# A change to a kernel

A Trainium2 kernel in raw Bass. Each change is traced through the code before it is run; then its result is given, and at the end why.

## The inputs

From the reference program:

~~~python
kernel_name = 'mk_cond_resid_d2_seqx_r8_f7ff6c'
~~~

The reference program's inputs, by name, type and shape:

~~~text
x: float32 [128, 32, 512]
itok_B_78_3631: int32 [128]
itok_B_2_6: int32 [128]
L0_cond_log_dt: float32 [32]
L0_cond_C: float32 [32, 64, 2]
L0_cond_log_A_real: float32 [32, 64]
L0_cond_A_imag: float32 [32, 64]
L0_cond_D: float32 [32]
L1_cond_W_gate: float32 [1376, 512]
L1_cond_W_up: float32 [1376, 512]
L1_cond_W_down: float32 [512, 1376]
L1_cond_A_gate: float32 [1, 16, 16, 512]
L1_cond_B_gate: float32 [1, 16, 1376, 16]
L1_cond_A_up: float32 [1, 16, 16, 512]
L1_cond_B_up: float32 [1, 16, 1376, 16]
L1_cond_A_down: float32 [1, 16, 16, 1376]
L1_cond_B_down: float32 [1, 16, 512, 16]
~~~

## The kernel

This version passes the check below. Parts that the changes do not touch are left out, as marked.

~~~python
from contextlib import ExitStack
import concourse.bass as bass
from concourse import mybir
F32 = mybir.dt.float32
F16 = mybir.dt.float16
I32 = mybir.dt.int32
ALU = mybir.AluOpType
ACT = mybir.ActivationFunctionType
P = 128
NB, NH, NL = 128, 32, 512
NST = 64
FF = 1376
R = 16
NAD = 16
KL = NL // P
FT = (FF + P - 1) // P
FLAST = FF - (FT - 1) * P
FH0 = 6 * P
FH1 = FF - FH0
FHS = [FH0, FH1]
CA, CC = 16, 32
KROW = NL + P
NW = 2 * KL * FF + FT * NL
WD0 = 2 * KL * FF
WCH = NW // NH
TB = 8
NT = NB // TB
TOK = TB * NH
Q = TOK // P
assert NW % NH == 0
S_X, S_W, S_T, S_ACT, S_T2 = 8.0, 256.0, 4.0, 4.0, 2.0
G_SCALE = S_X * S_W
O_SCALE = S_ACT * S_W
assert S_T * S_W == 0.5 * G_SCALE and S_T2 * S_W == 0.5 * O_SCALE
TWO_PI = 6.283185307179586
PI_HI, PI_MID = 6.28125, 0.0019350051879882812
PI_LO = TWO_PI - PI_HI - PI_MID
LN2 = 0.6931471805599453
LN2_HI = 0.693145751953125
LN2_LO = LN2 - LN2_HI
MAGIC = 12582912.0
EXP_C = [1 / 5040, 1 / 720, 1 / 120, 1 / 24, 1 / 6, 0.5, 1.0, 1.0]
NLA = 2 * KL * R * NAD // 2
LPARTS = [("A", h, NLA) for h in range(2)]
LPARTS += [("B", (blk, gu), FF) for blk in range(2) for gu in range(2)]
LPARTS += [("Ad", g, 4 * FT * R) for g in range(4)]
LPARTS += [("Bd", blk, NL) for blk in range(2)]
NLO = sum(n for _, _, n in LPARTS)
def build(nc, xt, wall, lora, ldt, lar, aim, cst, dvec, length, adapter, out):
    ctx = ExitStack()
    with ctx:
        def sb(name, shape, dt):
            return ctx.enter_context(nc.sbuf_tensor(name, shape, dt))
        def sem(name):
            return ctx.enter_context(nc.semaphore(name))
        krev = nc.dram_tensor("krev", [NH, KROW], F32, kind="Internal").ap()
        a_scr = nc.dram_tensor("a_scr", [NAD, P, 2, 2 * KL * R], F16, kind="Internal").ap()
        b_scr = nc.dram_tensor("b_scr", [NAD, 3, R, 2, FF], F16, kind="Internal").ap()
        ad_scr = nc.dram_tensor("ad_scr", [NAD, P, 2, FT * R], F16, kind="Internal").ap()
        bd_scr = nc.dram_tensor("bd_scr", [NAD, 2, R, 2, NL], F16, kind="Internal").ap()
# ... lines 61 to 63 left out
        up_lora = sb("up_lora", [P, 4 * 2 * FF], F16)
        lora_in = [up_lora[:, 4 * FF * i:4 * FF * i + 2 * FF].bitcast(F32) for i in range(2)]
        lora_hi = [up_lora[:, 4 * FF * i + 2 * FF:4 * FF * i + 3 * FF] for i in range(2)]
        lora_lo = [up_lora[:, 4 * FF * i + 3 * FF:4 * FF * i + 4 * FF] for i in range(2)]
        b_half = [up_lora[:, 0:8 * FH0].rearrange("p (j g f) -> p j g f", j=4, g=2),
                  up_lora[:, 8 * FH0:8 * FF].rearrange("p (j g f) -> p j g f", j=4, g=2)]
        a_buf = sb("a_buf", [P, TB, 2, KL, 2 * R], F16)
        ad_buf = sb("ad_buf", [P, TB, 2, FT, R], F16)
        bd_buf = sb("bd_buf", [P, Q, 2, NL], F16)
        xstage = sb("xstage", [P, 2, 2, KL, TB, NH], F16)
        wring = sb("wring", [P, 4, WCH], F32)
        act_hl = sb("act_hl", [P, FT, 2, TOK], F16)
# ... lines 76 to 82 left out
        mask = sg[:].rearrange("p a n -> p (a n)").rearrange("p (k b) -> p k b", k=KL)
# ... lines 84 to 86 left out
        tt = sb("tt", [P, Q * 2, 2, 3 * R], F16)
        t2 = sb("t2", [P, Q, P], F16)
        t2a = sb("t2a", [P, Q, P], F16)
        ident = sb("ident", [P, P], F16)
        ident_x = sb("ident_x", [P, P], F16)
        pair_sel = sb("pair_sel", [P, 2], F32)
        half_pi = sb("half_pi", [P, 1], F32)
        wf = [w_hi[:, :].bitcast(F32), w_lo[:, :].bitcast(F32)]
        NE = CA + CC + 1
        NX = NH * NE
        def tmp(i, n0, shape):
            n = 1
            for s in shape:
                n *= s
            v = wf[i][:, n0:n0 + n]
            if len(shape) == 2:
                v = v.rearrange("p (a b) -> p a b", a=shape[0])
            return v
        theta = tmp(0, 0, [NH, NE])
        turns = tmp(0, NX, [NH, NE])
        sin_t = tmp(0, 2 * NX, [NH, NE])
        cos_t = tmp(0, 3 * NX, [NH, NE])
        mag_t = tmp(0, 4 * NX, [NH, NE])
        tab1 = tmp(1, 0, [NH, NE])
        tab2 = tmp(1, NX, [NH, NE])
        g1 = tmp(1, 2 * NX, [NH, CA])
        g2 = tmp(1, 2 * NX + NH * CA, [NH, CA])
        drow = tmp(1, 2 * NX + 2 * NH * CA, [NH, CC])
        ksb = tmp(1, 2 * NX + 2 * NH * CA + NH * CC, [NH, CC])
        at1 = 2 * NX + 2 * NH * CA + 2 * NH * CC
        lags = wf[1][:, at1:at1 + NE]
        ioti = wf[1][:, at1 + 64:at1 + 64 + KL * NB]
        leni = wf[1][:, at1 + 64 + KL * NB:at1 + 64 + KL * NB + NB].bitcast(I32)
        lenf = wf[1][:, at1 + 64 + KL * NB + NB:at1 + 64 + KL * NB + 2 * NB]
# ... lines 121 to 123 left out
        dval = wf[1][0:1, at1 + P + CA:at1 + P + CA + NH]
        small0 = at1 + P + CA + NH
        s0 = [0]
        def col(n=NH):
            s0[0] += n
            assert small0 + s0[0] <= NW // 2
            return wf[1][:, small0 + s0[0] - n:small0 + s0[0]]
        ex_in, ex_k, ex_r, ex_p, ex_o = [col(2 * NH) for _ in range(5)]
        a_im, c_re, c_im, a_re, d_re, d_im, e_re, e_im, w_re, w_im, den, ct_re, ct_im, u1, u2, coef_p, coef_q = \
            [col() for _ in range(17)]
        ps = ctx.enter_context(nc.psum_tensor("ps", [P, 8, 512], F32))
        s_par = sem("s_par")
        s_x = sem("s_x")
        s_pool = sem("s_pool")
        s_v = sem("s_v")
        s_a = sem("s_a")
# ... lines 140 to 142 left out
        HB = 4
# ... lines 144 to 150 left out
        s_wl = sem("s_wl")
        s_li = [sem(f"s_li{i}") for i in range(2)]
        s_lc = sem("s_lc")
        s_lo = [sem(f"s_lo{i}") for i in range(2)]
        s_ga = sem("s_ga")
        s_gb = [sem(f"s_gb{i}") for i in range(2)]
        s_gad = sem("s_gad")
# ... lines 158 to 163 left out
        s_tm = sem("s_tm")
# ... lines 165 to 180 left out
        def wait(eng, s, v):
            if not isinstance(v, int) or v > 0:
                eng.wait_ge(s, v)
        block = ctx.enter_context(nc.Block())
        NPAR = 11
        N_STORE = {"A": 2, "B": 3, "Ad": 2, "Bd": 4}
        STORES = []
        for i, (kind, _, _) in enumerate(LPARTS):
            STORES.append((STORES[i - 2] if i >= 2 else 0) + N_STORE[kind])
        V_STEP = {}
        V_KSB = [0]
        def vector_part_a(dve, v):
            n = [0]
            def step(ins, name=None):
                n[0] += 1
                ins.then_inc(s_v, 1)
                dve.wait_ge(s_v, n[0])
                if name:
                    V_STEP[name] = n[0]
            def exp_poly(x, k, r, p, o):
                step(v.tensor_scalar(k, x, 1 / LN2, -125.0, ALU.mult, ALU.max))
                step(v.tensor_scalar(k, k, 126.0, MAGIC, ALU.min, ALU.add))
                step(v.tensor_scalar(k, k, MAGIC, None, ALU.subtract))
                step(v.scalar_tensor_tensor(r, k, -LN2_HI, x, ALU.mult, ALU.add))
                step(v.scalar_tensor_tensor(r, k, -LN2_LO, r, ALU.mult, ALU.add))
                step(v.tensor_scalar(p, r, EXP_C[0], None, ALU.mult))
                for c in EXP_C[1:-1]:
                    step(v.scalar_tensor_tensor(p, p, c, r, ALU.add, ALU.mult))
                step(v.tensor_scalar(o.bitcast(I32), k, 127.0, 8388608.0, ALU.add, ALU.mult))
                step(v.scalar_tensor_tensor(o, p, 1.0, o, ALU.add, ALU.mult))
            def bc(x, m):
                return x.unsqueeze(2).to_broadcast([x.shape[0], NH, m])
            dve.wait_ge(s_par, 16 * NPAR)
            dve.wait_ge(s_pool, 12)
            step(v.tensor_copy(lenf, leni))
            step(v.tensor_tensor(mask, lenf.unsqueeze(1).to_broadcast([P, KL, NB]),
                                 ioti.rearrange("p (k b) -> p k b", k=KL), ALU.is_gt))
            step(v.memset(drow[0:1], 0.0))
            step(v.tensor_copy(drow[0:1, :, CC - 1], dval))
            step(v.memset(tt[:], 0.0))
            step(v.memset(pair_sel[:], 0.0))
            for b in range(4):
                step(v.memset(pair_sel[32 * b:32 * b + 32, b % 2:b % 2 + 1], 1.0))
            step(v.memset(t2[:], 0.0))
            exp_poly(ex_in, ex_k, ex_r, ex_p, ex_o)
            dt = ex_o[:, 0:NH]
            step(v.tensor_tensor(d_im, a_im, dt, ALU.mult))
            lagb = lags.unsqueeze(1).to_broadcast([P, NH, NE])
            step(v.tensor_tensor(theta, bc(d_im, NE), lagb, ALU.mult))
            step(v.tensor_scalar(turns, theta, 1 / TWO_PI, MAGIC, ALU.mult, ALU.add))
            step(v.tensor_scalar(turns, turns, MAGIC, None, ALU.subtract))
            for c in (PI_HI, PI_MID, PI_LO):
                step(v.scalar_tensor_tensor(theta, turns, -c, theta, ALU.mult, ALU.add))
            step(v.tensor_scalar(theta, theta, 3.1415925, -3.1415925, ALU.min, ALU.max), "theta")
            step(v.scalar_tensor_tensor(turns, theta, -1.0, theta, ALU.mult, ALU.max), "abs_theta")
            step(v.tensor_scalar(a_re, ex_o[:, NH:2 * NH], -1.0, None, ALU.mult))
            step(v.tensor_tensor(d_re, a_re, dt, ALU.mult))
            step(v.tensor_tensor(mag_t, bc(d_re, NE), lagb, ALU.mult), "mag")
            exp_poly(d_re, ex_k[:, 0:NH], ex_r[:, 0:NH], ex_p[:, 0:NH], ex_o[:, 0:NH])
            dve.wait_ge(s_a, 3)
            last = NE - 1
            step(v.tensor_tensor(e_re, ex_o[:, 0:NH], cos_t[:, :, last], ALU.mult))
            step(v.tensor_tensor(e_im, ex_o[:, 0:NH], sin_t[:, :, last], ALU.mult))
            step(v.tensor_scalar(e_re, e_re, 1.0, None, ALU.subtract))
            step(v.tensor_tensor(u1, a_re, a_re, ALU.mult))
            step(v.tensor_tensor(u2, a_im, a_im, ALU.mult))
            step(v.tensor_tensor(u1, u1, u2, ALU.add))
            step(v.reciprocal(den, u1))
            step(v.tensor_tensor(u1, e_re, a_re, ALU.mult))
            step(v.tensor_tensor(u2, e_im, a_im, ALU.mult))
            step(v.tensor_tensor(u1, u1, u2, ALU.add))
            step(v.tensor_tensor(w_re, u1, den, ALU.mult))
# ... lines 253 to 264 left out
            step(v.tensor_scalar(coef_p[low], ct_im[low], -2.0, None, ALU.mult))
            step(v.tensor_scalar(coef_q[top], ct_im[top], -2.0, None, ALU.mult))
            step(v.tensor_scalar(coef_q[low], ct_re[low], -2.0, None, ALU.mult))
            step(v.tensor_tensor(tab1, mag_t, sin_t, ALU.mult))
            step(v.tensor_tensor(tab2, mag_t, cos_t, ALU.mult))
            step(v.tensor_tensor(g1, bc(coef_p, CA), tab2[:, :, 0:CA], ALU.mult))
            step(v.tensor_tensor(g2, bc(coef_q, CA), tab1[:, :, 0:CA], ALU.mult))
            step(v.tensor_tensor(g1, g1, g2, ALU.add))
            step(v.tensor_copy(tab1[top, :, CA:CA + CC], tab2[top, :, CA:CA + CC]), "factors")
            dve.wait_ge(s_k, 1)
            step(v.tensor_copy(ksb[0:CA].rearrange("p h c -> p (h c)"),
                               ps[0:CA, 4:6, :].rearrange("p a n -> p (a n)")))
# ... lines 277 to 281 left out
            def head(h, j):
                dve.wait_ge(s_y, h + 1)
                v.tensor_tensor(ym[:, j % 2, :], ps[:, j % 2, :], mask.rearrange("p k b -> p (k b)"),
                                ALU.mult).then_inc(s_ym, 1)
                dve.wait_ge(s_wh, h + 1)
                v.scalar_tensor_tensor(w_lo[:, bass.ds(h * WCH, WCH)], wring[:, j, :], S_W,
                                       w_hi[:, bass.ds(h * WCH, WCH)], ALU.mult, ALU.subtract).then_inc(s_wl, 1)
                xs = x1[:, :, bass.ds(h, 1), :].rearrange("p k a b -> p k (a b)")
                dve.wait_ge(s_ym, h + 1)
                v.tensor_tensor(xs, xs, ym[:, j % 2, :].rearrange("p (k b) -> p k b", k=KL),
                                ALU.add).then_inc(s_x1, 1)
# ... lines 293 to 356 left out
            def tile(t, par, first, last):
                for m in range(FT):
                    block_act(t, par, m)
                    if m == 0 and not first:
                        lora_down(t - 1)
                    if m == 1 and not first:
                        down_turned(t - 1)
                    if m == 2 and not first:
                        evacuate(t - 1)
                    if m == 3 and not last:
                        stage_lo(t + 1, 1 - par)
                    if m == 6 and not last:
                        lora_pairs(t + 1)
# ... lines 370 to 379 left out
        @block.scalar
        def _(act):
            s = nc.scalar
            act.wait_ge(s_v, V_STEP["theta"])
            s.activation(sin_t, theta, ACT.Sin).then_inc(s_a, 1)
            act.wait_ge(s_v, V_STEP["abs_theta"])
            s.activation(cos_t, turns, ACT.Sin, bias=half_pi[:, 0:1], scale=-1.0).then_inc(s_a, 1)
            act.wait_ge(s_v, V_STEP["mag"])
            s.activation(mag_t, mag_t, ACT.Exp).then_inc(s_a, 1)
            def head(g, j, first):
                h = g * HB + j
                act.wait_ge(s_s[j], 16 * (g + 1))
                if not first:
                    act.wait_ge(s_y, h - 1)
                s.activation(toep[:, j % 2, :], s_ring[:, j, ::-1], ACT.Copy).then_inc(s_r, 1)
                act.wait_ge(s_w[j], 16 * (g + 1))
                s.activation(w_hi[:, bass.ds(h * WCH, WCH)], wring[:, j, :], ACT.Copy, scale=S_W).then_inc(s_wh, 1)
# ... lines 397 to 430 left out
            def tile(t, par, first, last):
                for m in range(FT):
                    block_act(t, par, m)
                    if m == 2 and not first:
                        evacuate(t - 1)
                    if m == 3 and not last:
                        stage_hi(t + 1, 1 - par)
                    if m == 8 and not last:
                        pairs_turned(t + 1, 1 - par)
# ... lines 440 to 447 left out
        @block.tensor
        def _(pe):
            mm = nc.tensor.matmul
            pe.wait_ge(s_v, V_STEP["factors"])
            for i in range(2):
                mm(ps[0:CA, 4 + i, :], onehot, drow[0:1].rearrange("p h c -> p (h c)")[:, 512 * i:512 * i + 512],
                   start=True, stop=False, skip_group_check=True)
            for h in range(NH):
                c0 = CC * (h % 16)
                last = mm(ps[0:CA, 4 + h // 16, c0:c0 + CC], g1[:, h, :], tab1[:, h, CA:CA + CC],
                          start=False, stop=True, skip_group_check=True)
            last.then_inc(s_k, 1)
            def head(h, j, first):
                pe.wait_ge(s_r, h + 1)
                if not first:
                    pe.wait_ge(s_ym, h - 1)
                for lk in range(KL):
                    for mk in range(lk + 1):
                        last = mm(ps[:, j % 2, lk * P:(lk + 1) * P], toep[:, j % 2, (lk - mk) * P:(lk - mk + 1) * P],
                                  x1[:, mk, bass.ds(h, 1), :].rearrange("p a b -> p (a b)"),
                                  start=(mk == 0), stop=(mk == lk))
                last.then_inc(s_y, 1)
# ... lines 470 to 489 left out
            def turn_pairs(t):
                pe.wait_ge(s_tt, (t + 1) * 2)
                wait(pe, s_t2a, t - 1)
                for g in range(2):
                    for q in range(Q):
                        last = nc.tensor.transpose(ps[0:3 * 2 * R, 6, (g * Q + q) * 64:(g * Q + q) * 64 + 64].bitcast(F16),
                                                   tt[:, q * 2 + g].rearrange("p j n -> p (j n)"), ident[:])
                last.then_inc(s_tp, 1)
            def gate_up(t, par, m):
                n = t * FT + m
                turn = (par + m) % 2
                f = min(P, FF - m * P)
                wait(pe, s_af, n - 1)
                if m == 0:
                    pe.wait_ge(s_tm, t + 1)
                if m * P == 0:
                    pe.wait_ge(s_gb[0], 16 * TB * (t + 1))
                if m * P == FH0:
                    pe.wait_ge(s_gb[1], 16 * TB * (t + 1))
                half = 1 if m * P >= FH0 else 0
                fo = m * P - half * FH0
                for g in range(2):
# ... lines 512 to 515 left out
                            w = (w_hi, w_lo)[we]
                            mm(o, w[:, c0:c0 + f], xstage[:, par, xe, k].rearrange("p b h -> p (b h)"),
                               start=(k == 0 and we == 0 and xe == 0), stop=False)
                    for j in range(4):
                        last = mm(ps[0:f, turn, g * TOK + 64 * j:g * TOK + 64 * j + 64],
                                  b_half[half][0:3 * 2 * R, j, g, fo:fo + f],
                                  t_mov[0:3 * 2 * R, par, g, j // 2, 64 * (j % 2):64 * (j % 2) + 64],
# ... lines 523 to 547 left out
            def finish(t, par):
                pe.wait_ge(s_t2a, t + 1)
                pe.wait_ge(s_gbd, 16 * TB * (t + 1))
                for q in range(Q):
                    for e in range(2):
                        mm(ps[:, 2 + q, :], t2a[:, q, :], bd_buf[:, q, e, :], start=False, stop=False)
                    for k in range(KL):
                        for e in range(2):
                            last = mm(ps[:, 2 + q, k * P:(k + 1) * P], xstage[:, par, e, k, 4 * q:4 * q + 4, :].rearrange("p b h -> p (b h)"),
                                      ident_x[:], start=False, stop=(k == KL - 1 and e == 1))
                last.then_inc(s_acc, 1)
            def tile(t, par, first, last):
                for m in range(FT):
                    gate_up(t, par, m)
                    if not first:
                        if m == 0:
                            down(t - 1, FT - 1)
                        if m == 1:
                            turn_down(t - 1)
                        if m == 2:
                            finish(t - 1, 1 - par)
                    if m == 6 and not last:
                        lora_a(t + 1, 1 - par)
                    if m == 8 and not last:
                        turn_pairs(t + 1)
                    for d in DOWN_AT.get(m, ()):
                        down(t, d)
            DOWN_AT = {4: (0, 1, 2), 5: (3, 4), 6: (5,), 7: (6,), 8: (7,), 9: (8,), 10: (9,)}
            lora_a(0, 0)
            turn_pairs(0)
            tile(0, 0, True, False)
            with pe.Fori(0, (NT - 2) // 2) as g:
                tile(g * 2 + 1, 1, False, False)
# ... lines 581 to 584 left out
            finish(NT - 1, 1)
        @block.sync
        def _(sp):
            sp.dma_start(ex_in[:, 0:NH], ldt.partition_broadcast(P)).then_inc(s_par, 16)
            for i in range(2):
                h = slice(NST * i, NST * (i + 1))
                sp.dma_start(ex_in[h, NH:2 * NH], lar).then_inc(s_par, 16)
                sp.dma_start(a_im[h, :], aim).then_inc(s_par, 16)
                sp.dma_start(c_re[h, :], cst[0]).then_inc(s_par, 16)
                sp.dma_start(c_im[h, :], cst[1]).then_inc(s_par, 16)
            sp.dma_start(leni, length.partition_broadcast(P)).then_inc(s_par, 16)
            sp.dma_start(dval, dvec.unsqueeze(0)).then_inc(s_par, 16)
            for g in range(NH // HB):
                sp.dma_start(x1[:, :, g * HB:(g + 1) * HB, :],
                             xt[:, g].rearrange("p k (h b) -> p k h b", h=HB)).then_inc(s_x, 16)
            sp.wait_ge(s_pool, 1)
            sp.dma_start(krev[:, NL:KROW], zrow).then_inc(s_kd, 16)
            sp.wait_ge(s_v, V_KSB[0])
# ... lines 603 to 611 left out
            def strip(h):
                return bass.AP(krev.tensor, h * KROW, [[1, P], [1, NL]])
            for j in range(HB):
                head_loads(j, j, True)
            with sp.Fori(1, NH // HB) as g:
                for j in range(HB):
                    head_loads(g * HB + j, j, False)
            for i in range(2):
                sp.wait_ge(s_lo[i], 16 * STORES[len(LPARTS) - 2 + i])
            def indices(t):
                return [sp.value_load(adapter[:, bass.ds(t * TB + j, 1)], min_val=0, max_val=NAD - 1)
                        for j in range(TB)]
            def fetch_a(t):
                idx = indices(t)
                wait(sp, s_ta, t)
                for j, a in enumerate(idx):
                    sp.dma_start(a_buf[:, j].rearrange("p e k n -> p e (k n)"),
                                 a_scr[bass.ds(a, 1)].squeeze(0)).then_inc(s_ga, 16)
            def fetch_rest(t, prev):
                idx = indices(t)
                for half in range(2):
                    if prev:
                        sp.wait_ge(s_gu, (t - 1) * FT + (FH0 // P if half == 0 else FT))
                    f0 = FH0 * half
                    for j, a in enumerate(idx):
                        r0 = 3 * R * (j % 2)
                        sp.dma_start(b_half[half][r0:r0 + 3 * R, j // 2],
                                     b_scr[bass.ds(a, 1), :, :, :, f0:f0 + FHS[half]]
                                     .rearrange("a e r g f -> (a e r) g f")).then_inc(s_gb[half], 16)
                if prev:
                    sp.wait_ge(s_d, t * FT)
                for j, a in enumerate(idx):
                    sp.dma_start(ad_buf[:, j].rearrange("p e k n -> p e (k n)"),
                                 ad_scr[bass.ds(a, 1)].squeeze(0)).then_inc(s_gad, 16)
                if prev:
                    sp.wait_ge(s_acc, t)
                for j, a in enumerate(idx):
                    r0 = 2 * R * (j % 4)
                    sp.dma_start(bd_buf[r0:r0 + 2 * R, j // 4],
                                 bd_scr[bass.ds(a, 1)].rearrange("a e r g f -> (a e r) g f")).then_inc(s_gbd, 16)
            def store(t):
                sp.wait_ge(s_ev0, t + 1)
                sp.wait_ge(s_ev1, t + 1)
                sp.dma_start(out[bass.ds(t * TOK, TOK), :].rearrange("(q p) n -> p q n", q=Q), out_sb[:])\
                    .then_inc(s_out, 16)
            fetch_a(0)
            fetch_rest(0, False)
            fetch_a(1)
            fetch_rest(1, True)
            with sp.Fori(2, NT) as t:
                store(t - 2)
                fetch_a(t)
                fetch_rest(t, True)
            store(NT - 2)
            store(NT - 1)
            sp.wait_ge(s_out, 16 * NT)
        @block.gpsimd
        def _(pool):
            g = nc.gpsimd
            g.memset(zrow, 0.0).then_inc(s_pool, 1)
            g.iota(lags[:, 0:CA], [[-CC, CA]], base=CC * (CA - 1), channel_multiplier=0,
                   allow_small_or_imprecise_dtypes=True).then_inc(s_pool, 1)
            g.iota(lags[:, CA:CA + CC], [[-1, CC]], base=CC - 1, channel_multiplier=0,
                   allow_small_or_imprecise_dtypes=True).then_inc(s_pool, 1)
            g.memset(lags[:, CA + CC:NE], 1.0).then_inc(s_pool, 1)
            g.iota(ioti.rearrange("p (k b) -> p k b", k=KL), [[P, KL], [0, NB]], base=0, channel_multiplier=1,
                   allow_small_or_imprecise_dtypes=True).then_inc(s_pool, 1)
            g.memset(onehot, 0.0).then_inc(s_pool, 1)
            g.memset(ident[:], 0.0).then_inc(s_pool, 1)
            g.memset(ident_x[:], 0.0).then_inc(s_pool, 1)
            pool.wait_ge(s_pool, 8)
            g.memset(onehot[:, CA - 1:CA], 1.0).then_inc(s_pool, 1)
            for m, v in ((ident, 1.0), (ident_x, O_SCALE / S_X)):
                g.affine_select(out=m[:], in_=m[:], compare_op=ALU.not_equal, fill=v, base=0,
                                pattern=[[-1, P]], channel_multiplier=1).then_inc(s_pool, 1)
            g.memset(half_pi[:], TWO_PI / 4).then_inc(s_pool, 1)
            off = [sum(n for _, _, n in LPARTS[:i]) for i in range(len(LPARTS))]
            def load(i):
                if i >= 2:
                    pool.wait_ge(s_lc, 3 * (i - 1))
                n = LPARTS[i][2]
                pool.dma_start(lora_in[i % 2][:, 0:n], lora[:, off[i]:off[i] + n]).then_inc(s_li[i % 2], 16)
            load(0)
            load(1)
            for i, (kind, part, n) in enumerate(LPARTS):
                v, hi, lo = lora_in[i % 2][:, 0:n], lora_hi[i % 2][:, 0:n], lora_lo[i % 2][:, 0:n]
                pool.wait_ge(s_li[i % 2], 16 * (i // 2 + 1))
                g.tensor_scalar(v, v, S_W, None, ALU.mult).then_inc(s_lc, 1)
                if i >= 2:
                    pool.wait_ge(s_lo[i % 2], 16 * STORES[i - 2])
                pool.wait_ge(s_lc, 3 * i + 1)
                g.tensor_copy(hi, v).then_inc(s_lc, 1)
                pool.wait_ge(s_lc, 3 * i + 2)
                g.tensor_tensor(lo, v, hi, ALU.subtract).then_inc(s_lc, 1)
                if i + 2 < len(LPARTS):
                    load(i + 2)
                pool.wait_ge(s_lc, 3 * i + 3)
                if kind == "A":
                    a0 = part * (NAD // 2)
                    for e, src in enumerate((hi, lo)):
                        pool.dma_start(a_scr[a0:a0 + NAD // 2, :, e, :].rearrange("a p n -> p a n"),
                                       src.rearrange("p (a n) -> p a n", a=NAD // 2)).then_inc(s_lo[i % 2], 16)
                elif kind == "B":
                    blk, gu = part
                    for e, src in enumerate((hi, hi, lo)):
                        for_a = b_scr[8 * blk:8 * blk + 8, e, :, gu, :]
                        pool.dma_start(for_a, src).then_inc(s_lo[i % 2], 16)
                elif kind == "Ad":
                    for e, src in enumerate((hi, lo)):
                        pool.dma_start(ad_scr[4 * part:4 * part + 4, :, e, :].rearrange("a p n -> p a n"),
                                       src.rearrange("p (a n) -> p a n", a=4)).then_inc(s_lo[i % 2], 16)
                else:
                    for d in range(2):
                        for e, src in enumerate((hi, lo)):
                            pool.dma_start(bd_scr[8 * part:8 * part + 8, d, :, e, :], src).then_inc(s_lo[i % 2], 16)
def kernel(x, itok_B_78_3631, itok_B_2_6, L0_cond_log_dt, L0_cond_C, L0_cond_log_A_real, L0_cond_A_imag, L0_cond_D,
           L1_cond_W_gate, L1_cond_W_up, L1_cond_W_down, L1_cond_A_gate, L1_cond_B_gate, L1_cond_A_up,
           L1_cond_B_up, L1_cond_A_down, L1_cond_B_down):
# ... lines 730 to 732 left out
    def arr(a):
        return np.asarray(a)
    xt = arr(x).transpose(2, 1, 0).reshape(KL, P, NH // 4, 4 * NB).transpose(1, 2, 0, 3)
    wall = np.zeros((P, NW), np.float32)
# ... lines 737 to 749 left out
    parts += [ad[:, g] for g in range(4)]
    bd = arr(L1_cond_B_down)[0].transpose(0, 2, 1).reshape(NAD * R, NL)
    parts += [bd[:P], bd[P:]]
    ins = {
        "xt": xt, "wall": wall, "lora": np.concatenate(parts, axis=1),
        "ldt": arr(L0_cond_log_dt), "lar": arr(L0_cond_log_A_real).T, "aim": arr(L0_cond_A_imag).T,
        "cst": arr(L0_cond_C).transpose(2, 1, 0), "dvec": arr(L0_cond_D),
        "length": arr(itok_B_78_3631), "adapter": arr(itok_B_2_6).reshape(1, NB),
    }
    nc = bacc.Bacc("TRN2", target_bir_lowering=False, num_devices=1)
    arrays, aps = {}, {}
    for name, a in ins.items():
        a = np.ascontiguousarray(a)
        arrays[name] = a
        aps[name] = nc.dram_tensor(name, a.shape, mybir.dt.from_np(a.dtype), kind="ExternalInput").ap()
    y = nc.dram_tensor("y", (NB * NH, NL), F32, kind="ExternalOutput").ap()
    build(nc, out=y, **aps)
# ... lines 767 to 769 left out
~~~

## The check

Each version is built for the chip and then run in the instruction-level simulator with its race detector on. The run must end, and the outputs must be finite and agree with the reference within bounds. A version can fail by a data race, a semaphore race, a deadlock, NaN or inf, wrong values, a read of memory that it has not written, or a refusal by the build. The simulator fills memory that was never written with NaN and refuses most reads of bytes that still belong to an earlier tile.

## Change 1, to the kernel above

~~~diff
--- before.py
+++ after.py
@@ -33,8 +33,8 @@
 O_SCALE = S_ACT * S_W
 assert S_T * S_W == 0.5 * G_SCALE and S_T2 * S_W == 0.5 * O_SCALE
 TWO_PI = 6.283185307179586
-PI_HI, PI_MID = 6.28125, 0.0019350051879882812
-PI_LO = TWO_PI - PI_HI - PI_MID
+PI_HI = 6.28125
+PI_LO = TWO_PI - PI_HI
 LN2 = 0.6931471805599453
 LN2_HI = 0.693145751953125
 LN2_LO = LN2 - LN2_HI
@@ -46,7 +46,7 @@
 LPARTS += [("Ad", g, 4 * FT * R) for g in range(4)]
 LPARTS += [("Bd", blk, NL) for blk in range(2)]
 NLO = sum(n for _, _, n in LPARTS)
-def build(nc, xt, wall, lora, ldt, lar, aim, cst, dvec, length, adapter, out):
+def build(nc, xt, wall, lora, par, dvec, length, adapter, out):
     ctx = ExitStack()
     with ctx:
         def sb(name, shape, dt):
@@ -69,7 +69,8 @@
                   up_lora[:, 8 * FH0:8 * FF].rearrange("p (j g f) -> p j g f", j=4, g=2)]
         a_buf = sb("a_buf", [P, TB, 2, KL, 2 * R], F16)
         ad_buf = sb("ad_buf", [P, TB, 2, FT, R], F16)
-        bd_buf = sb("bd_buf", [P, Q, 2, NL], F16)
+        down_lora = sb("down_lora", [P, 2 * FT * R * TB], F16)
+        bd_buf = down_lora[:, 0:Q * 2 * NL].rearrange("p (q e n) -> p q e n", q=Q, e=2)
         xstage = sb("xstage", [P, 2, 2, KL, TB, NH], F16)
         wring = sb("wring", [P, 4, WCH], F32)
         act_hl = sb("act_hl", [P, FT, 2, TOK], F16)
@@ -91,6 +92,7 @@
         ident_x = sb("ident_x", [P, P], F16)
         pair_sel = sb("pair_sel", [P, 2], F32)
         half_pi = sb("half_pi", [P, 1], F32)
+        adapter_sb = sb("adapter_sb", [1, NB], I32)
         wf = [w_hi[:, :].bitcast(F32), w_lo[:, :].bitcast(F32)]
         NE = CA + CC + 1
         NX = NH * NE
@@ -107,8 +109,9 @@
         sin_t = tmp(0, 2 * NX, [NH, NE])
         cos_t = tmp(0, 3 * NX, [NH, NE])
         mag_t = tmp(0, 4 * NX, [NH, NE])
-        tab1 = tmp(1, 0, [NH, NE])
-        tab2 = tmp(1, NX, [NH, NE])
+        FAC1, STEP, FAC2 = slice(0, CA), CA, slice(CA + 1, NE)
+        abs_t = tmp(1, 0, [NH, NE])
+        fac2 = tmp(1, NX, [NH, CC])
         g1 = tmp(1, 2 * NX, [NH, CA])
         g2 = tmp(1, 2 * NX + NH * CA, [NH, CA])
         drow = tmp(1, 2 * NX + 2 * NH * CA, [NH, CC])
@@ -128,9 +131,12 @@
             s0[0] += n
             assert small0 + s0[0] <= NW // 2
             return wf[1][:, small0 + s0[0] - n:small0 + s0[0]]
-        ex_in, ex_k, ex_r, ex_p, ex_o = [col(2 * NH) for _ in range(5)]
-        a_im, c_re, c_im, a_re, d_re, d_im, e_re, e_im, w_re, w_im, den, ct_re, ct_im, u1, u2, coef_p, coef_q = \
-            [col() for _ in range(17)]
+        params = col(5 * NH)
+        ex_in = params[:, 0:2 * NH]
+        a_im, c_re, c_im = [params[:, i * NH:(i + 1) * NH] for i in (2, 3, 4)]
+        ex_k, ex_r, ex_p, ex_o = [col(2 * NH) for _ in range(4)]
+        a_re, d_re, d_im, e_re, e_im, w_re, w_im, den, ct_re, ct_im, u1, u2, coef_p, coef_q = \
+            [col() for _ in range(14)]
         ps = ctx.enter_context(nc.psum_tensor("ps", [P, 8, 512], F32))
         s_par = sem("s_par")
         s_x = sem("s_x")
@@ -151,6 +157,9 @@
         s_wl = sem("s_wl")
         s_li = [sem(f"s_li{i}") for i in range(2)]
         s_lc = sem("s_lc")
+        s_lh = sem("s_lh")
+        s_mag = sem("s_mag")
+        s_lo2 = [sem(f"s_lo2{i}") for i in range(2)]
         s_lo = [sem(f"s_lo{i}") for i in range(2)]
         s_ga = sem("s_ga")
         s_gb = [sem(f"s_gb{i}") for i in range(2)]
@@ -182,11 +191,26 @@
             if not isinstance(v, int) or v > 0:
                 eng.wait_ge(s, v)
         block = ctx.enter_context(nc.Block())
-        NPAR = 11
+        NPAR = 4
         N_STORE = {"A": 2, "B": 3, "Ad": 2, "Bd": 4}
-        STORES = []
+        N_FIRST = sum(kind in ("A", "B") for kind, _, _ in LPARTS)
+        STORES, LC = [], []
         for i, (kind, _, _) in enumerate(LPARTS):
-            STORES.append((STORES[i - 2] if i >= 2 else 0) + N_STORE[kind])
+            STORES.append((STORES[i - 2] if i >= 2 and i != N_FIRST and i != N_FIRST + 1 else 0) + N_STORE[kind])
+            LC.append((LC[-1] if i else 0) + (1 if i < N_FIRST else 3))
+        OFF = [sum(n for _, _, n in LPARTS[:i]) for i in range(len(LPARTS))]
+        def store_sem(i):
+            return (s_lo if i < N_FIRST else s_lo2)[i % 2]
+        def piece(i):
+            n = LPARTS[i][2]
+            if i >= N_FIRST:
+                flat = down_lora[:, :] if i % 2 else ad_buf[:].rearrange("p b e k r -> p (b e k r)")
+                return flat[:, 0:2 * n].bitcast(F32), flat[:, 2 * n:3 * n], flat[:, 3 * n:4 * n]
+            return lora_in[i % 2][:, 0:n], lora_hi[i % 2][:, 0:n], lora_lo[i % 2][:, 0:n]
+        def load_piece(pool, i):
+            if i >= 2:
+                pool.wait_ge(s_lc, LC[i - 2])
+            pool.dma_start(piece(i)[0], lora[:, OFF[i]:OFF[i] + LPARTS[i][2]]).then_inc(s_li[i % 2], 16)
         V_STEP = {}
         V_KSB = [0]
         def vector_part_a(dve, v):
@@ -211,41 +235,29 @@
             def bc(x, m):
                 return x.unsqueeze(2).to_broadcast([x.shape[0], NH, m])
             dve.wait_ge(s_par, 16 * NPAR)
-            dve.wait_ge(s_pool, 12)
-            step(v.tensor_copy(lenf, leni))
-            step(v.tensor_tensor(mask, lenf.unsqueeze(1).to_broadcast([P, KL, NB]),
-                                 ioti.rearrange("p (k b) -> p k b", k=KL), ALU.is_gt))
-            step(v.memset(drow[0:1], 0.0))
-            step(v.tensor_copy(drow[0:1, :, CC - 1], dval))
-            step(v.memset(tt[:], 0.0))
-            step(v.memset(pair_sel[:], 0.0))
-            for b in range(4):
-                step(v.memset(pair_sel[32 * b:32 * b + 32, b % 2:b % 2 + 1], 1.0))
-            step(v.memset(t2[:], 0.0))
             exp_poly(ex_in, ex_k, ex_r, ex_p, ex_o)
             dt = ex_o[:, 0:NH]
+            step(v.tensor_scalar(a_re, ex_o[:, NH:2 * NH], -1.0, None, ALU.mult))
+            step(v.tensor_tensor(d_re, a_re, dt, ALU.mult), "d_re")
             step(v.tensor_tensor(d_im, a_im, dt, ALU.mult))
+            dve.wait_ge(s_pool, 14)
             lagb = lags.unsqueeze(1).to_broadcast([P, NH, NE])
             step(v.tensor_tensor(theta, bc(d_im, NE), lagb, ALU.mult))
             step(v.tensor_scalar(turns, theta, 1 / TWO_PI, MAGIC, ALU.mult, ALU.add))
             step(v.tensor_scalar(turns, turns, MAGIC, None, ALU.subtract))
-            for c in (PI_HI, PI_MID, PI_LO):
-                step(v.scalar_tensor_tensor(theta, turns, -c, theta, ALU.mult, ALU.add))
+            step(v.scalar_tensor_tensor(theta, turns, -PI_HI, theta, ALU.mult, ALU.add))
+            step(v.scalar_tensor_tensor(theta, turns, -PI_LO, theta, ALU.mult, ALU.add))
             step(v.tensor_scalar(theta, theta, 3.1415925, -3.1415925, ALU.min, ALU.max), "theta")
-            step(v.scalar_tensor_tensor(turns, theta, -1.0, theta, ALU.mult, ALU.max), "abs_theta")
-            step(v.tensor_scalar(a_re, ex_o[:, NH:2 * NH], -1.0, None, ALU.mult))
-            step(v.tensor_tensor(d_re, a_re, dt, ALU.mult))
-            step(v.tensor_tensor(mag_t, bc(d_re, NE), lagb, ALU.mult), "mag")
-            exp_poly(d_re, ex_k[:, 0:NH], ex_r[:, 0:NH], ex_p[:, 0:NH], ex_o[:, 0:NH])
-            dve.wait_ge(s_a, 3)
-            last = NE - 1
-            step(v.tensor_tensor(e_re, ex_o[:, 0:NH], cos_t[:, :, last], ALU.mult))
-            step(v.tensor_tensor(e_im, ex_o[:, 0:NH], sin_t[:, :, last], ALU.mult))
-            step(v.tensor_scalar(e_re, e_re, 1.0, None, ALU.subtract))
+            step(v.scalar_tensor_tensor(abs_t, theta, -1.0, theta, ALU.mult, ALU.max), "abs_theta")
             step(v.tensor_tensor(u1, a_re, a_re, ALU.mult))
             step(v.tensor_tensor(u2, a_im, a_im, ALU.mult))
             step(v.tensor_tensor(u1, u1, u2, ALU.add))
             step(v.reciprocal(den, u1))
+            exp_poly(d_re, ex_k[:, 0:NH], ex_r[:, 0:NH], ex_p[:, 0:NH], ex_o[:, 0:NH])
+            dve.wait_ge(s_a, 4)
+            step(v.tensor_tensor(e_re, ex_o[:, 0:NH], cos_t[:, :, STEP], ALU.mult))
+            step(v.tensor_tensor(e_im, ex_o[:, 0:NH], sin_t[:, :, STEP], ALU.mult))
+            step(v.tensor_scalar(e_re, e_re, 1.0, None, ALU.subtract))
             step(v.tensor_tensor(u1, e_re, a_re, ALU.mult))
             step(v.tensor_tensor(u2, e_im, a_im, ALU.mult))
             step(v.tensor_tensor(u1, u1, u2, ALU.add))
@@ -265,12 +277,19 @@
             step(v.tensor_scalar(coef_p[low], ct_im[low], -2.0, None, ALU.mult))
             step(v.tensor_scalar(coef_q[top], ct_im[top], -2.0, None, ALU.mult))
             step(v.tensor_scalar(coef_q[low], ct_re[low], -2.0, None, ALU.mult))
-            step(v.tensor_tensor(tab1, mag_t, sin_t, ALU.mult))
-            step(v.tensor_tensor(tab2, mag_t, cos_t, ALU.mult))
-            step(v.tensor_tensor(g1, bc(coef_p, CA), tab2[:, :, 0:CA], ALU.mult))
-            step(v.tensor_tensor(g2, bc(coef_q, CA), tab1[:, :, 0:CA], ALU.mult))
+            step(v.tensor_tensor(g1, bc(coef_p, CA), cos_t[:, :, FAC1], ALU.mult))
+            step(v.tensor_tensor(g2, bc(coef_q, CA), sin_t[:, :, FAC1], ALU.mult))
             step(v.tensor_tensor(g1, g1, g2, ALU.add))
-            step(v.tensor_copy(tab1[top, :, CA:CA + CC], tab2[top, :, CA:CA + CC]), "factors")
+            step(v.tensor_tensor(g1, g1, mag_t[:, :, FAC1], ALU.mult))
+            dve.wait_ge(s_a, 5)
+            step(v.tensor_tensor(fac2, mag_t[:, :, FAC2], sin_t[:, :, FAC2], ALU.mult), "factors")
+            step(v.tensor_copy(drow[0:1, :, CC - 1], dval), "drow")
+            step(v.tensor_copy(lenf, leni))
+            step(v.tensor_tensor(mask, lenf.unsqueeze(1).to_broadcast([P, KL, NB]),
+                                 ioti.rearrange("p (k b) -> p k b", k=KL), ALU.is_gt))
+            step(v.memset(pair_sel[:], 0.0))
+            for b in range(4):
+                step(v.memset(pair_sel[32 * b:32 * b + 32, b % 2:b % 2 + 1], 1.0))
             dve.wait_ge(s_k, 1)
             step(v.tensor_copy(ksb[0:CA].rearrange("p h c -> p (h c)"),
                                ps[0:CA, 4:6, :].rearrange("p a n -> p (a n)")))
@@ -380,12 +399,28 @@
         @block.scalar
         def _(act):
             s = nc.scalar
+            def split_piece(i):
+                v, hi, _ = piece(i)
+                act.wait_ge(s_li[i % 2], 16 * (i // 2 + 1))
+                if i >= 2:
+                    act.wait_ge(store_sem(i - 2), 16 * STORES[i - 2])
+                s.activation(hi, v, ACT.Copy, scale=S_W).then_inc(s_lh, 1)
+                act.wait_ge(s_lh, 2 * i + 1)
+                s.activation(v, v, ACT.Copy, scale=S_W).then_inc(s_lh, 1)
+            top, low = slice(0, NST), slice(NST, 2 * NST)
+            act.wait_ge(s_mag, 1)
+            s.activation(mag_t, mag_t, ACT.Exp).then_inc(s_a, 1)
+            split_piece(0)
             act.wait_ge(s_v, V_STEP["theta"])
-            s.activation(sin_t, theta, ACT.Sin).then_inc(s_a, 1)
+            s.activation(sin_t[:, :, 0:CA + 1], theta[:, :, 0:CA + 1], ACT.Sin).then_inc(s_a, 1)
+            s.activation(sin_t[low, :, FAC2], theta[low, :, FAC2], ACT.Sin).then_inc(s_a, 1)
             act.wait_ge(s_v, V_STEP["abs_theta"])
-            s.activation(cos_t, turns, ACT.Sin, bias=half_pi[:, 0:1], scale=-1.0).then_inc(s_a, 1)
-            act.wait_ge(s_v, V_STEP["mag"])
-            s.activation(mag_t, mag_t, ACT.Exp).then_inc(s_a, 1)
+            s.activation(cos_t[:, :, 0:CA + 1], abs_t[:, :, 0:CA + 1], ACT.Sin, bias=half_pi[:, 0:1],
+                         scale=-1.0).then_inc(s_a, 1)
+            s.activation(sin_t[top, :, FAC2], abs_t[top, :, FAC2], ACT.Sin, bias=half_pi[top, 0:1],
+                         scale=-1.0).then_inc(s_a, 1)
+            for i in range(1, N_FIRST):
+                split_piece(i)
             def head(g, j, first):
                 h = g * HB + j
                 act.wait_ge(s_s[j], 16 * (g + 1))
@@ -448,13 +483,13 @@
         @block.tensor
         def _(pe):
             mm = nc.tensor.matmul
-            pe.wait_ge(s_v, V_STEP["factors"])
+            pe.wait_ge(s_v, V_STEP["drow"])
             for i in range(2):
                 mm(ps[0:CA, 4 + i, :], onehot, drow[0:1].rearrange("p h c -> p (h c)")[:, 512 * i:512 * i + 512],
                    start=True, stop=False, skip_group_check=True)
             for h in range(NH):
                 c0 = CC * (h % 16)
-                last = mm(ps[0:CA, 4 + h // 16, c0:c0 + CC], g1[:, h, :], tab1[:, h, CA:CA + CC],
+                last = mm(ps[0:CA, 4 + h // 16, c0:c0 + CC], g1[:, h, :], fac2[:, h, :],
                           start=False, stop=True, skip_group_check=True)
             last.then_inc(s_k, 1)
             def head(h, j, first):
@@ -495,13 +530,11 @@
                         last = nc.tensor.transpose(ps[0:3 * 2 * R, 6, (g * Q + q) * 64:(g * Q + q) * 64 + 64].bitcast(F16),
                                                    tt[:, q * 2 + g].rearrange("p j n -> p (j n)"), ident[:])
                 last.then_inc(s_tp, 1)
-            def gate_up(t, par, m):
+            def gate_up(t, par, m, between=None):
                 n = t * FT + m
                 turn = (par + m) % 2
                 f = min(P, FF - m * P)
                 wait(pe, s_af, n - 1)
-                if m == 0:
-                    pe.wait_ge(s_tm, t + 1)
                 if m * P == 0:
                     pe.wait_ge(s_gb[0], 16 * TB * (t + 1))
                 if m * P == FH0:
@@ -516,6 +549,10 @@
                             w = (w_hi, w_lo)[we]
                             mm(o, w[:, c0:c0 + f], xstage[:, par, xe, k].rearrange("p b h -> p (b h)"),
                                start=(k == 0 and we == 0 and xe == 0), stop=False)
+                    if m == 0 and g == 0:
+                        if between is not None:
+                            between()
+                        pe.wait_ge(s_tm, t + 1)
                     for j in range(4):
                         last = mm(ps[0:f, turn, g * TOK + 64 * j:g * TOK + 64 * j + 64],
                                   b_half[half][0:3 * 2 * R, j, g, fo:fo + f],
@@ -558,7 +595,7 @@
                 last.then_inc(s_acc, 1)
             def tile(t, par, first, last):
                 for m in range(FT):
-                    gate_up(t, par, m)
+                    gate_up(t, par, m, (lambda: turn_pairs(0)) if first and m == 0 else None)
                     if not first:
                         if m == 0:
                             down(t - 1, FT - 1)
@@ -574,7 +611,6 @@
                         down(t, d)
             DOWN_AT = {4: (0, 1, 2), 5: (3, 4), 6: (5,), 7: (6,), 8: (7,), 9: (8,), 10: (9,)}
             lora_a(0, 0)
-            turn_pairs(0)
             tile(0, 0, True, False)
             with pe.Fori(0, (NT - 2) // 2) as g:
                 tile(g * 2 + 1, 1, False, False)
@@ -585,15 +621,10 @@
             finish(NT - 1, 1)
         @block.sync
         def _(sp):
-            sp.dma_start(ex_in[:, 0:NH], ldt.partition_broadcast(P)).then_inc(s_par, 16)
-            for i in range(2):
-                h = slice(NST * i, NST * (i + 1))
-                sp.dma_start(ex_in[h, NH:2 * NH], lar).then_inc(s_par, 16)
-                sp.dma_start(a_im[h, :], aim).then_inc(s_par, 16)
-                sp.dma_start(c_re[h, :], cst[0]).then_inc(s_par, 16)
-                sp.dma_start(c_im[h, :], cst[1]).then_inc(s_par, 16)
+            sp.dma_start(params, par).then_inc(s_par, 16)
+            sp.dma_start(dval, dvec.unsqueeze(0)).then_inc(s_par, 16)
             sp.dma_start(leni, length.partition_broadcast(P)).then_inc(s_par, 16)
-            sp.dma_start(dval, dvec.unsqueeze(0)).then_inc(s_par, 16)
+            sp.dma_start(adapter_sb[:], adapter).then_inc(s_par, 16)
             for g in range(NH // HB):
                 sp.dma_start(x1[:, :, g * HB:(g + 1) * HB, :],
                              xt[:, g].rearrange("p k (h b) -> p k h b", h=HB)).then_inc(s_x, 16)
@@ -616,19 +647,17 @@
             with sp.Fori(1, NH // HB) as g:
                 for j in range(HB):
                     head_loads(g * HB + j, j, False)
-            for i in range(2):
-                sp.wait_ge(s_lo[i], 16 * STORES[len(LPARTS) - 2 + i])
+            for i in range(N_FIRST - 2, N_FIRST):
+                sp.wait_ge(store_sem(i), 16 * STORES[i])
             def indices(t):
-                return [sp.value_load(adapter[:, bass.ds(t * TB + j, 1)], min_val=0, max_val=NAD - 1)
+                return [sp.value_load(adapter_sb[:, bass.ds(t * TB + j, 1)], min_val=0, max_val=NAD - 1)
                         for j in range(TB)]
-            def fetch_a(t):
-                idx = indices(t)
+            def fetch_a(t, idx):
                 wait(sp, s_ta, t)
                 for j, a in enumerate(idx):
                     sp.dma_start(a_buf[:, j].rearrange("p e k n -> p e (k n)"),
                                  a_scr[bass.ds(a, 1)].squeeze(0)).then_inc(s_ga, 16)
-            def fetch_rest(t, prev):
-                idx = indices(t)
+            def fetch_rest(t, idx, prev):
                 for half in range(2):
                     if prev:
                         sp.wait_ge(s_gu, (t - 1) * FT + (FH0 // P if half == 0 else FT))
@@ -640,6 +669,9 @@
                                      .rearrange("a e r g f -> (a e r) g f")).then_inc(s_gb[half], 16)
                 if prev:
                     sp.wait_ge(s_d, t * FT)
+                else:
+                    for i in range(len(LPARTS) - 2, len(LPARTS)):
+                        sp.wait_ge(store_sem(i), 16 * STORES[i])
                 for j, a in enumerate(idx):
                     sp.dma_start(ad_buf[:, j].rearrange("p e k n -> p e (k n)"),
                                  ad_scr[bass.ds(a, 1)].squeeze(0)).then_inc(s_gad, 16)
@@ -654,14 +686,17 @@
                 sp.wait_ge(s_ev1, t + 1)
                 sp.dma_start(out[bass.ds(t * TOK, TOK), :].rearrange("(q p) n -> p q n", q=Q), out_sb[:])\
                     .then_inc(s_out, 16)
-            fetch_a(0)
-            fetch_rest(0, False)
-            fetch_a(1)
-            fetch_rest(1, True)
+            first = indices(0)
+            fetch_a(0, first)
+            fetch_rest(0, first, False)
+            second = indices(1)
+            fetch_a(1, second)
+            fetch_rest(1, second, True)
             with sp.Fori(2, NT) as t:
+                idx = indices(t)
                 store(t - 2)
-                fetch_a(t)
-                fetch_rest(t, True)
+                fetch_a(t, idx)
+                fetch_rest(t, idx, True)
             store(NT - 2)
             store(NT - 1)
             sp.wait_ge(s_out, 16 * NT)
@@ -671,59 +706,63 @@
             g.memset(zrow, 0.0).then_inc(s_pool, 1)
             g.iota(lags[:, 0:CA], [[-CC, CA]], base=CC * (CA - 1), channel_multiplier=0,
                    allow_small_or_imprecise_dtypes=True).then_inc(s_pool, 1)
-            g.iota(lags[:, CA:CA + CC], [[-1, CC]], base=CC - 1, channel_multiplier=0,
+            g.iota(lags[:, FAC2], [[-1, CC]], base=CC - 1, channel_multiplier=0,
                    allow_small_or_imprecise_dtypes=True).then_inc(s_pool, 1)
-            g.memset(lags[:, CA + CC:NE], 1.0).then_inc(s_pool, 1)
+            g.memset(lags[:, STEP:STEP + 1], 1.0).then_inc(s_pool, 1)
             g.iota(ioti.rearrange("p (k b) -> p k b", k=KL), [[P, KL], [0, NB]], base=0, channel_multiplier=1,
                    allow_small_or_imprecise_dtypes=True).then_inc(s_pool, 1)
             g.memset(onehot, 0.0).then_inc(s_pool, 1)
             g.memset(ident[:], 0.0).then_inc(s_pool, 1)
             g.memset(ident_x[:], 0.0).then_inc(s_pool, 1)
-            pool.wait_ge(s_pool, 8)
+            g.memset(drow[0:1], 0.0).then_inc(s_pool, 1)
+            g.memset(tt[:], 0.0).then_inc(s_pool, 1)
+            g.memset(t2[:], 0.0).then_inc(s_pool, 1)
+            pool.wait_ge(s_pool, 11)
             g.memset(onehot[:, CA - 1:CA], 1.0).then_inc(s_pool, 1)
             for m, v in ((ident, 1.0), (ident_x, O_SCALE / S_X)):
                 g.affine_select(out=m[:], in_=m[:], compare_op=ALU.not_equal, fill=v, base=0,
                                 pattern=[[-1, P]], channel_multiplier=1).then_inc(s_pool, 1)
             g.memset(half_pi[:], TWO_PI / 4).then_inc(s_pool, 1)
-            off = [sum(n for _, _, n in LPARTS[:i]) for i in range(len(LPARTS))]
-            def load(i):
-                if i >= 2:
-                    pool.wait_ge(s_lc, 3 * (i - 1))
-                n = LPARTS[i][2]
-                pool.dma_start(lora_in[i % 2][:, 0:n], lora[:, off[i]:off[i] + n]).then_inc(s_li[i % 2], 16)
-            load(0)
-            load(1)
+            pool.wait_ge(s_v, V_STEP["d_re"])
+            g.tensor_tensor(mag_t, d_re.unsqueeze(2).to_broadcast([P, NH, NE]),
+                            lags.unsqueeze(1).to_broadcast([P, NH, NE]), ALU.mult).then_inc(s_mag, 1)
+            load_piece(pool, 0)
+            load_piece(pool, 1)
             for i, (kind, part, n) in enumerate(LPARTS):
-                v, hi, lo = lora_in[i % 2][:, 0:n], lora_hi[i % 2][:, 0:n], lora_lo[i % 2][:, 0:n]
-                pool.wait_ge(s_li[i % 2], 16 * (i // 2 + 1))
-                g.tensor_scalar(v, v, S_W, None, ALU.mult).then_inc(s_lc, 1)
-                if i >= 2:
-                    pool.wait_ge(s_lo[i % 2], 16 * STORES[i - 2])
-                pool.wait_ge(s_lc, 3 * i + 1)
-                g.tensor_copy(hi, v).then_inc(s_lc, 1)
-                pool.wait_ge(s_lc, 3 * i + 2)
+                v, hi, lo = piece(i)
+                if i < N_FIRST:
+                    pool.wait_ge(s_lh, 2 * (i + 1))
+                else:
+                    pool.wait_ge(s_li[i % 2], 16 * (i // 2 + 1))
+                    g.tensor_scalar(v, v, S_W, None, ALU.mult).then_inc(s_lc, 1)
+                    for_slot = STORES[i - 2] * 16
+                    if i >= N_FIRST + 2:
+                        pool.wait_ge(store_sem(i - 2), for_slot)
+                    pool.wait_ge(s_lc, LC[i] - 2)
+                    g.tensor_copy(hi, v).then_inc(s_lc, 1)
+                    pool.wait_ge(s_lc, LC[i] - 1)
                 g.tensor_tensor(lo, v, hi, ALU.subtract).then_inc(s_lc, 1)
                 if i + 2 < len(LPARTS):
-                    load(i + 2)
-                pool.wait_ge(s_lc, 3 * i + 3)
+                    load_piece(pool, i + 2)
+                pool.wait_ge(s_lc, LC[i])
                 if kind == "A":
                     a0 = part * (NAD // 2)
                     for e, src in enumerate((hi, lo)):
                         pool.dma_start(a_scr[a0:a0 + NAD // 2, :, e, :].rearrange("a p n -> p a n"),
-                                       src.rearrange("p (a n) -> p a n", a=NAD // 2)).then_inc(s_lo[i % 2], 16)
+                                       src.rearrange("p (a n) -> p a n", a=NAD // 2)).then_inc(store_sem(i), 16)
                 elif kind == "B":
                     blk, gu = part
                     for e, src in enumerate((hi, hi, lo)):
                         for_a = b_scr[8 * blk:8 * blk + 8, e, :, gu, :]
-                        pool.dma_start(for_a, src).then_inc(s_lo[i % 2], 16)
+                        pool.dma_start(for_a, src).then_inc(store_sem(i), 16)
                 elif kind == "Ad":
                     for e, src in enumerate((hi, lo)):
                         pool.dma_start(ad_scr[4 * part:4 * part + 4, :, e, :].rearrange("a p n -> p a n"),
-                                       src.rearrange("p (a n) -> p a n", a=4)).then_inc(s_lo[i % 2], 16)
+                                       src.rearrange("p (a n) -> p a n", a=4)).then_inc(store_sem(i), 16)
                 else:
                     for d in range(2):
                         for e, src in enumerate((hi, lo)):
-                            pool.dma_start(bd_scr[8 * part:8 * part + 8, d, :, e, :], src).then_inc(s_lo[i % 2], 16)
+                            pool.dma_start(bd_scr[8 * part:8 * part + 8, d, :, e, :], src).then_inc(store_sem(i), 16)
 def kernel(x, itok_B_78_3631, itok_B_2_6, L0_cond_log_dt, L0_cond_C, L0_cond_log_A_real, L0_cond_A_imag, L0_cond_D,
            L1_cond_W_gate, L1_cond_W_up, L1_cond_W_down, L1_cond_A_gate, L1_cond_B_gate, L1_cond_A_up,
            L1_cond_B_up, L1_cond_A_down, L1_cond_B_down):
@@ -750,10 +789,13 @@
     parts += [ad[:, g] for g in range(4)]
     bd = arr(L1_cond_B_down)[0].transpose(0, 2, 1).reshape(NAD * R, NL)
     parts += [bd[:P], bd[P:]]
+    c = arr(L0_cond_C)
+    par = [np.broadcast_to(arr(L0_cond_log_dt), (NST, NH)), arr(L0_cond_log_A_real).T, arr(L0_cond_A_imag).T,
+           c[:, :, 0].T, c[:, :, 1].T]
+    par = np.tile(np.concatenate(par, axis=1), (2, 1))
     ins = {
         "xt": xt, "wall": wall, "lora": np.concatenate(parts, axis=1),
-        "ldt": arr(L0_cond_log_dt), "lar": arr(L0_cond_log_A_real).T, "aim": arr(L0_cond_A_imag).T,
-        "cst": arr(L0_cond_C).transpose(2, 1, 0), "dvec": arr(L0_cond_D),
+        "par": par, "dvec": arr(L0_cond_D),
         "length": arr(itok_B_78_3631), "adapter": arr(itok_B_2_6).reshape(1, NB),
     }
     nc = bacc.Bacc("TRN2", target_bir_lowering=False, num_devices=1)
~~~

### Trace

1. Hunks in order.
 - `PI_MID` goes; the reduction has two terms.
 - `build` takes `par` for `ldt, lar, aim, cst`.
 - `down_lora` is added, with `bd_buf` as a view of it; `adapter_sb` is added.
 - `abs_t` and `fac2` replace `tab1` and `tab2`; the step column moves to index 16.
 - `params` packs five columns.
 - Semaphores `s_lh`, `s_mag`, `s_lo2` are added.
 - `NPAR = 4`; `STORES` changes; `LC`, `store_sem`, `piece`, `load_piece` are new.
 - Vector setup is reordered and its pool wait is 14.
 - ACT does `Exp`, split sines and `split_piece`.
 - PE waits on `drow`; `turn_pairs(0)` and the `s_tm` wait move inside `gate_up`.
 - SP loads four parameters, takes indices from SBUF, and waits for the down stores later.
 - Pool does the memsets and `mag_t`, and leaves the up-part scaling to ACT.
 - The host builds `par`.

2. Parameters. The host concatenates five [64,32] arrays and tiles them to [128,160]. `params = col(5 * NH)` is [128,160]. Columns 0:64 are log_dt and log_A_real; `a_im, c_re, c_im` are blocks 2, 3, 4. The old `transpose(2, 1, 0)` slices equal `c[:, :, 0].T` and `c[:, :, 1].T`. The column budget was 10+17=27 units of NH and is now 5+8+14=27, so the assert keeps its value. Four DMAs give 64, and DVE waits for `16 * NPAR` = 64.

3. Does SP read `adapter_sb` before its DMA lands? SP has no wait of its own on `s_par`. It does run `sp.wait_ge(s_v, V_KSB[0])`, and DVE reaches that step only after `s_par` 64. The index reads come later. The dtype is I32 and the row is [1,128]. The largest index is 15*8+7=127.

4. Pool counts: zrow 1, lags 2, 3, 4, ioti 5, onehot 6, ident 7, ident_x 8, drow 9, tt 10, t2 11, onehot one 12, affine selects 13 and 14, `half_pi` 15. DVE waits for 14, so lags, drow, tt, t2, onehot and both identities are done. `half_pi` is not covered. Who orders the ACT read of `half_pi`?

5. ACT first runs `act.wait_ge(s_mag, 1)`. `s_mag` rises on completion of pool's `mag_t` product, which follows the `half_pi` memset in the same queue. The Trainium skill's GPSIMD reference says a core starts instruction N+1 only when its share of N is finished, and completion needs all eight cores. So completion of the product includes every core's share of the memset. Its warning concerns another core's partitions being read by the next Pool instruction, which is not this case. The `half_pi` read is ordered.

6. Pool's product reads `lags` after `pool.wait_ge(s_pool, 11)` and `d_re` after `V_STEP["d_re"]`. The second `exp_poly` only reads `d_re`, so it does not conflict. All pool increments up to 15 precede pool's wait on `s_v`, and DVE's `d_re` step precedes the DVE wait for 14, so there is no cycle.

7. ACT counts: Exp 1, sine of columns 0:17 is 2, low sine 3, cosine of columns 0:17 is 4, top cosine 5. DVE waits for 4, then reads `cos_t` and `sin_t` at column 16 and columns 0:16, all written. `mag_t` is complete from 1. It waits for 5 before `fac2`, whose source is columns 17:49 (32 columns), written for both partition halves. Unwritten `cos_t[:, :, FAC2]` is never read on the printed lines.

8. Algebra: g1 = (p·cos + q·sin)·mag equals the old sum of products. `fac2` is mag·cos on top and mag·sin below, as `tab1` was after its copy. `den` is computed before `u1` is reused. Does the two-term reduction lose accuracy? 6.28125 is 201/32, so turns times it stays exact for turns in the thousands. The low product adds an error near 1e-7, below the rounding already in a large `theta`.

9. Overlay in `wf[1]`: `abs_t` takes 0:1568, `fac2` 1568:2592, and `g1` starts at 3136. PE reads `g1`, `fac2`, `drow` after `V_STEP["drow"]`, a later step than `factors`, and DVE waits for `s_k` before its heads overwrite `w_lo`. ACT heads overwrite `w_hi` only after strips that follow the ksb step. Lines of vector_part_a are left out in part.

10. LoRA counts by hand. `N_FIRST` = 6. STORES = 2,2,5,5,8,8 then 2,2,4,4,8,8. LC = 1..6, then 9,12,15,18,21,24.
 - Piece 0: `s_li[0]` 16, hi gives `s_lh` 1, ACT waits for 1, scaled v gives 2; pool waits for 2, lo gives `s_lc` 1; `load_piece(2)` waits for LC[0]=1; two stores give `s_lo[0]` 32.
 - Piece 2: ACT waits for `s_lo[0]` 32 before overwriting hi; pool writes lo only after `s_lh` 6, so the lo stores are covered too.
 - Piece 5: `s_lh` 12, stores bring `s_lo[1]` to 128.
 - Piece 6: scaled 7 = LC−2, hi 8 = LC−1, lo 9.
 - Piece 8: waits for `s_lo2[0]` 32. Piece 10: total 8·16=128.

 Pieces 6 and 7 take fresh buffers, so they need no store wait.

11. Sizes: n=704 for Ad, 4n=2816 halves; `ad_buf` has 8·2·11·16=2816 and `down_lora` 2816, both exact. `bd_buf` takes 2048. Bd uses n=512. The float views start at offset 0.

12. Can SP fetch over pieces still in flight? `b_half` and `a_scr` fetches follow waits for pieces 4 and 5 at 128 each. `ad_buf` and `bd_buf` fetches follow the `else` branch for pieces 10 and 11, again 128 each, covering every down store. That closes both read-after-write in DRAM and reuse in SBUF.

13. Cycles: pool waits on ACT splits, ACT on pool loads and stores, neither on PE. The ACT splits precede the heads and do not need SP. Nothing closes a loop.

14. PE: for t=0 the g=0 matmuls now precede `turn_pairs(0)`. The transposes go to bank 6 while bank 0's sum is open; `first_mm` effects stay within a bank, per the Trainium skill's PSUM page. The g=1 start comes after g=0 has finished. The `s_tm` wait still precedes the first `t_mov` read.

15. The early matmuls read `w_hi`, `w_lo` and `xstage` without `s_tt` or `s_tm` before them. `lora_a(t)` precedes them in PE order and must have waited for staging, which follows the heads on DVE and ACT. lora_a, stage_hi and stage_lo are left out in part, so this remains the least visible link. In steady state lora_a(t+1) runs at m=6, ahead of the next tile.

16. SBUF grows by 1536+512 bytes; the total cannot be formed from the printed lines. Register lists stay at eight live indices in the loop.

17. Forecast: no fault is found. The riskiest new access is ACT's read of `half_pi`, one beyond the count of 14, closed by `act.wait_ge(s_mag, 1)`. The early `w_lo` reads come second. A pass is expected.

Verdict before the run: it passes the check (chance of passing: 80 in 100).

### Result

The version passed the check.

## Why change 1 passed

A near version failed with a data race:

~~~text
RaceCondition: Single-core race (core 0)
WRITE(up_lora) without proper synchronization with prior op READ(up_lora) which is Pool instruction #66, but this WRITE is only synchronized with Pool instructions through #47. The current op is SDMA packets on HWDGE queue of SP (qSPDynamicHW) engines 0,1,2,3,4,5,6,7,8,9,10,11,12,13,14,15 (#86 on engine 0).
Prior Instruction I-4927 :  PL TensorTensor wait:S[s_lc]>=14 out=[dt.float16@up_lora_set+4128:[[11008, 128], [1, 704]]] in=[dt.float32@up_lora_set:[[5504, 128], [1, 704]], dt.float16@up_lora_set+2752:[[11008, 128], [1, 704]]] op=AluOpType.subtract  update:S[s_lc]++1
[cut]
~~~

From that version to this one:

~~~diff
--- before.py
+++ after.py
@@ -70,5 +70,6 @@
         a_buf = sb("a_buf", [P, TB, 2, KL, 2 * R], F16)
         ad_buf = sb("ad_buf", [P, TB, 2, FT, R], F16)
-        bd_buf = sb("bd_buf", [P, Q, 2, NL], F16)
+        down_lora = sb("down_lora", [P, 2 * FT * R * TB], F16)
+        bd_buf = down_lora[:, 0:Q * 2 * NL].rearrange("p (q e n) -> p q e n", q=Q, e=2)
         xstage = sb("xstage", [P, 2, 2, KL, TB, NH], F16)
         wring = sb("wring", [P, 4, WCH], F32)
@@ -203,4 +204,7 @@
         def piece(i):
             n = LPARTS[i][2]
+            if i >= N_FIRST:
+                flat = down_lora[:, :] if i % 2 else ad_buf[:].rearrange("p b e k r -> p (b e k r)")
+                return flat[:, 0:2 * n].bitcast(F32), flat[:, 2 * n:3 * n], flat[:, 3 * n:4 * n]
             return lora_in[i % 2][:, 0:n], lora_hi[i % 2][:, 0:n], lora_lo[i % 2][:, 0:n]
         def load_piece(pool, i):
@@ -733,5 +737,6 @@
                     g.tensor_scalar(v, v, S_W, None, ALU.mult).then_inc(s_lc, 1)
                     for_slot = STORES[i - 2] * 16
-                    pool.wait_ge(store_sem(i - 2), for_slot)
+                    if i >= N_FIRST + 2:
+                        pool.wait_ge(store_sem(i - 2), for_slot)
                     pool.wait_ge(s_lc, LC[i] - 2)
                     g.tensor_copy(hi, v).then_inc(s_lc, 1)
~~~

The fragile place is SP's early fetch. The change shortens its wait to pieces 4 and 5: `for i in range(N_FIRST - 2, N_FIRST)`. The next fetches write `b_half`, a view of `up_lora`, while Pool may still be splitting pieces 6 to 11.

What keeps this right is the branch in `piece`: `flat = down_lora[:, :] if i % 2 else ad_buf[:]...`. Pieces 6 to 11 no longer touch `up_lora`. Their own buffers are refetched only after the `else` waits for pieces 10 and 11, each 16·8 = 128.

The near version lacked that branch. Its message shows a Pool subtract waiting for `s_lc` 14 and reading 704 columns from `up_lora`. LC[8] is 15, so LC−1 = 14 names piece 8, an Ad piece; `up_lora_set+4128` is 3·FF, the even slot's lo. The SP DMA that overwrote `up_lora` is likely a `b_half` fetch, since those are SP's writes there.

The kernel before the change was protected by SP's wait for the last two pieces before any fetch. The deciding rule is the race message's: a write must be ordered after earlier reads of the same bytes. The buffer layout comes from the code.

On a chip. No chip run of this version is shown, and a pass in the simulator leaves that open.

The trace in hindsight. The forecast was right. Step 12 decided it, with the buffers in steps 10 and 11: `up_lora` is refetched after pieces 4 and 5, the down buffers after pieces 10 and 11. It did not say outright that sharing `up_lora` would race, and step 17 ranked `half_pi` riskiest, which the near run does not support.

Step 13 is false in "do not need SP": piece 0 follows `act.wait_ge(s_mag, 1)`, whose Pool product waits for `V_STEP["d_re"]`, and pieces 1 to 5 also follow `act.wait_ge(s_v, V_STEP["theta"])`. DVE reaches both steps only after SP's four parameter DMAs bring `s_par` to 64. There is still no cycle.

The other counts (STORES, LC, 2816, 2048, 1536+512) recount correctly. Step 15 rested on left-out lines, and step 9 partly did; the pass settles both for the simulator, as it does the unformed space total in step 16.

To carry over. When a wait before refilling a shared buffer is shortened to cover only the first pieces of a staged preparation, check which buffer every later piece still reads and writes, and that each such buffer has a full wait of its own before its refill.
